# Cross-attention with normalisation, then a permuted feed-forward layer, over eight images

A Trainium2 kernel in raw Bass, and a series of changes to it. Each change is traced through the code, then its result is given.

`plan` gives every stage of every image a time with `put`, and the resulting `order` is the program order that each engine function walks, running only its own stages. Buffers (`R`, `HX`, `RAW`, `FB`, `SM`, the banks of `PP`) pass between stages by tokens: `give` records a semaphore and count as the buffer's last use, and `take` pops only the tokens that earlier-planned stages have given. Each engine waits on the popped tokens and on its producers' counts in `at`, and raises its own semaphore with `then_inc`. Per image the kernel forms `S` products and `y` tiles, normalises, turns the rows and stores them to scratch. The feed-forward stage then gathers rows by `perm`, multiplies up and down with hi/lo float32r halves, and scatters into `outs`.

## The inputs

The reference program's inputs, by name, type and shape:

~~~text
x: float32 [8, 512, 2048]
ctx_4096: float32 [8, 512, 2048]
L0_xattn_Wt: float32 [512, 512]
L0_xattn_Wp: float32 [512, 512]
L0_xattn_Wg: float32 [512, 512]
L0_xattn_Wz: float32 [512, 64]
L0_xattn_gn_w: float32 [512]
L0_xattn_gn_b: float32 [512]
L0_ffn_up: float32 [16, 128, 512]
L0_ffn_down: float32 [16, 512, 128]
L0_ffn_perm: int32 [2048]
~~~

## The kernel

This version passes the check below. Parts that the changes do not touch are left out, as marked.

~~~python
from collections import Counter, defaultdict
from contextlib import ExitStack
import concourse.bass as bass
from concourse import mybir
F32 = mybir.dt.float32
F32R = mybir.dt.float32r
I32 = mybir.dt.int32
U32 = mybir.dt.uint32
ALU = mybir.AluOpType
ACT = mybir.ActivationFunctionType
AXIS = mybir.AxisListType
B = 8
C = 512
D = 2048
P = 128
NT = C // P
W = 512
NQ = D // W
ND = D // P
NM = 4
EPS = 1e-5
NRAW = 3
NFB = 6
TURN = [(15.9, 19.0, 22.3, 25.5)] + [(13.5, 17.7, 22.8, 30.65)] + [(13.5, 17.7, 22.2, 27.8)] + [(13.5, 18.8, 22.6, 27.8)] * 4
SBT = 5
CJ = 4
UPS = (0, 2, 3)
LOCAL = 3
STAGE = {(0, 0): (0, 1), (0, 1): (2, 3), (1, 0): (4, 5), (1, 1): (0, 1)}
S_EARLY = ([(-1 + 0.2 * dt, 0.5 + 0.2 * dt) for dt in range(4)],
           [(2.0, 2.5), (2.25, 2.75), (3.0, 3.25), (3.5, 3.75)])
S_LOAD = (-13, -10, -7, -2.8, -1, 3.2, 4.8, 6.8)
YHEADS = {1: (8, 9), 2: (4, 5, 6, 7)}
S_FIRST = ((-5.9, -4.9, -3.9, -2.9), (-9.9, -7.9, -5.9, -3.9))
S_LATE = {4: 2.55, 5: 2.8, 6: 3.3, 7: 4.4}
def units(i):
    if i == 0:
        return []
    if i == 1:
        return [(h, [0]) for h in range(8, 16)]
    half = [8 * (i % 2) + h for h in range(8)]
    if i == 2:
        half = half[6:] + half[:6]
    ws = [(h, [i - 2, i - 1]) for h in half]
    if i == B - 1:
        rest = [8 * ((i + 1) % 2) + h for h in range(8)]
        ws = ws[:1] + [(h, [i - 1]) for h in rest] + ws[1:] + [(h, [i]) for h in range(ND)]
    return ws
def blocks(i):
    return NT - 2 if i > LOCAL else NT - 1 if i == LOCAL else NT
def sums(i):
    return range(2 if i == LOCAL else 0, 4)
class Counts:
    def __init__(self):
        self.n = Counter()
        self.at = {}
    def up(self, signal, *key, sem=None, by=1):
        sem = sem or signal
        assert (signal, *key) not in self.at, (signal, key)
        self.n[sem] += by
        self.at[(signal, *key)] = (sem, self.n[sem])
        return (sem, self.n[sem])
    def dma(self, signal, *key, sem=None, count=1):
        return self.up(signal, *key, sem=sem, by=16 * count)
def plan():
# ... lines 66 to 70 left out
    def put(t, stage, *a):
        tasks.append((t, len(tasks), stage, a))
    def take(*buffers):
        return [t for k in buffers for t in held.pop(k, [])]
    def give(token, *buffers):
        for k in buffers:
            held[k].append(token)
    def ring(what, size):
        k = nxt[what] % size
        nxt[what] += 1
        return k
    def banks(k):
        return ("PP", k, 0), ("PP", k, 1)
    def parts(i):
        return (1, 2) if i == 0 or i % 2 else (2, 1)
    def s_half(i, dt):
        k = (dt + 2 * (i == 1)) % 4
        return ("R", 0 if k < 2 else parts(i)[0], k % 2)
    def y_unit(i, q):
        u, v = parts(i)
        return u if q % 2 else v
# ... lines 92 to 98 left out
    def s_hi(i, dt):
        free["shi", i, dt] = take(s_half(i, dt))
        slot["half", i, dt] = s_half(i, dt)[1:]
        give(n.up("shi", i, dt), ("raw", slot["s", i, dt // 2]))
        order.append(("s_hi", i, dt))
    def s_lo(i, dt):
        give(n.up("slo", i, dt), ("raw", slot["s", i, dt // 2]))
        order.append(("s_lo", i, dt))
    def s_hh(i, dt, c1):
        if dt == 0:
            free["sb", i, c1] = take(("PP", c1 // 2, c1 % 2))
        order.append(("s_hh", i, dt, c1))
    def s_mm(i, dt, c1):
        t = n.up("smm", i, dt, c1)
        if c1 == NT - 1:
            give(t, s_half(i, dt))
        order.append(("s_mm", i, dt, c1))
    def load_x(i, ct):
        free["x", i, ct] = take(("X", ct))
        n.dma("x", i, ct, sem=f"xin{ct}")
        order.append(("load_x", i, ct))
    def bn_x(i, ct, q):
        n.up("bn1", i, ct, q)
        order.append(("bn_x", i, ct, q))
# ... lines 123 to 128 left out
    def root_x(i):
        free["rs1", i] = take(("rs1",))
        n.up("ve1", i)
        n.up("rs1", i)
        order.append(("root_x", i))
    def load_c(i, q):
        k = slot["c", i, q] = ring("raw", NRAW)
        free["c", i, q] = take(("raw", k))
        n.dma("c", i, q, sem=f"raw{k}")
        order.append(("load_c", i, q))
    def y_hi(i, q):
        u = slot["y", i, q] = y_unit(i, q)
        free["yhi", i, q] = take(("R", u, 0), ("R", u, 1))
        give(n.up("yhi", i, q), ("raw", slot["c", i, q]))
        order.append(("y_hi", i, q))
    def y_lo(i, q):
        give(n.up("ylo", i, q), ("raw", slot["c", i, q]))
        order.append(("y_lo", i, q))
# ... lines 147 to 154 left out
    def add_c(i, q, ct):
        give(n.up("xc", i, q, ct), ("raw", slot["c", i, q]))
        order.append(("add_c", i, q, ct))
# ... lines 158 to 163 left out
    def store_sum(i):
        give(n.dma("vs", i, count=4), ("rowc",))
        order.append(("store_sum", i))
    def spread_sum(i):
        free["sb", i] = take(("FB", SBT))
        n.dma("sb", i, sem="sbt")
        order.append(("spread_sum", i))
    def s_fix(i, c1):
        t = n.up("sfix", i, c1)
        if c1 == NT - 1:
            give(t, ("FB", SBT), ("nmu",))
        order.append(("s_fix", i, c1))
    def s_evh(i, c1):
        if c1 == 0:
            free["sev", i] = take(("R", 0, 0), ("R", 0, 1))
        t = n.up("sevh", i, c1)
        give(t, ("PP", c1 // 2, c1 % 2))
        order.append(("s_evh", i, c1))
    def s_evl(i, c1):
        t = n.up("sevl", i, c1)
        give(t, ("PP", c1 // 2, c1 % 2))
# ... lines 185 to 193 left out
    def y_ev(i, q, pr):
        free["z", i, q, pr] = take(("Z", q, 2 * pr), ("Z", q, 2 * pr + 1))
        give(n.up("yev", i, q, pr), *banks(2 + pr))
        order.append(("y_ev", i, q, pr))
    def bn_y(i, q, ot):
        n.up("bny", i, q, ot)
        order.append(("bn_y", i, q, ot))
    def aggr_y(i):
        free["mvy", i] = take(("mvy",))
        for ot in range(NT + 1):
            n.up("mvy", i, ot)
        order.append(("aggr_y", i))
    def load_wph(i):
        free["wphl", i] = take(("HX",))
        n.dma("wphl", i)
        order.append(("load_wph", i))
# ... lines 210 to 224 left out
    def keep_wg():
        n.dma("wgk", count=2)
        order.append(("keep_wg",))
    def v_mm(i, ot):
# ... lines 229 to 234 left out
        order.append(("v_mm", i, ot))
    def v_att(i, ot):
        if ot == 0:
            free["att", i] = take(("att",))
# ... lines 239 to 243 left out
    def load_ab(r):
        free["ab", r] = take(*[("FB", k) for k in range(2, 6)])
        n.dma("ab", r, count=2)
        order.append(("load_ab", r))
    def ab_hi(r):
        free["abh", r] = take(("HX",))
        n.up("abh", r)
        order.append(("ab_hi", r))
    def ab_lo(r):
# ... lines 253 to 256 left out
        order.append(("ab_lo", r))
    def m_mm(r, e):
        free["mm", r, e] = take(*banks(2), *banks(3))
        t = n.up("mmm", r, e)
# ... lines 261 to 263 left out
    def m_ev(r, e, pr):
        free["mst", r, e, pr] = take(*[("FB", k) for k in STAGE[e, pr]])
        give(n.up("mev", r, e, pr), *banks(2 + pr))
        order.append(("m_ev", r, e, pr))
    def store_m(r, e, pr):
        give(n.dma("mst", 2 * (1 - r) + e, pr, sem=f"mst{e}{pr}"), *[("FB", k) for k in STAGE[e, pr]])
        order.append(("store_m", r, e, pr))
    def m_tile(i, c1):
        return c1 // 2 if i == LOCAL else c1
    def load_m(i, j):
# ... lines 274 to 276 left out
        order.append(("load_m", i, j))
    def s_dot(i, c1, g):
        if (c1, g) == (0, sums(i)[0]):
            free["dot", i] = take(("dot",))
# ... lines 281 to 292 left out
    def g_bank(i):
        return (3, 1) if i == 0 else (1, 1)
    def g_mean_mm(i):
        free["gm", i] = take(("PP", *g_bank(i)))
        give(n.up("gmm", i, 0), ("att",), *([("half",)] if i >= LOCAL else []))
        order.append(("g_mean_mm", i))
    def g_mean(i):
        for what in ("gm", "low", "high", "diff", "square", "sum", "att") if i >= LOCAL else ("gm", "diff", "square", "sum", "att"):
            n.up("gst", i, what)
        order.append(("g_mean", i))
    def g_var_mm(i):
        n.up("gmm", i, 1)
        order.append(("g_var_mm", i))
    def g_var_a(i):
        give(n.up("gst", i, "va"), ("PP", *g_bank(i)))
        n.up("gst", i, "vaa")
        order.append(("g_var_a", i))
    def g_root(i):
        n.up("gpw", i, 0)
        n.up("gpw", i, 1)
        order.append(("g_root", i))
# ... lines 314 to 319 left out
    def mean_x1(i):
# ... lines 321 to 324 left out
        order.append(("mean_x1", i))
    def x1_piece(i, ct, hf):
        t = n.up("x1", i, ct, hf)
        give(t, ("X", ct))
        if (ct, hf) == (NT - 1, 1):
            give(t, ("A",))
        order.append(("x1_piece", i, ct, hf))
    def square_x1(i, ct, hf):
        k = 2 * ct + hf
        if k == 0:
            free["sq", i] = take(("sq",))
        if i < B - 1:
            free["sqj", i, k] = take(*banks(2 + k % 2))
        t = n.up("sq", i, ct, hf)
        if i < B - 1:
            give(t, *banks(2 + k % 2))
        order.append(("square_x1", i, ct, hf))
    def sum_sq(i):
        free["vr", i] = take(("vr",))
        give(n.up("vr", i), ("sq",))
        order.append(("sum_sq", i))
    def root_x1(i):
        free["sd", i] = take(("sd",))
        for k in range(3):
            t = n.up("rs2", i, k)
            if k == 0:
                give(t, ("vr",))
        order.append(("root_x1", i))
    def shift_x1(i):
        free["nm2", i] = take(("nm2",))
        n.up("nm2", i)
        t = n.up("mb", i)
        give(t, ("bc",), ("nm1",))
        order.append(("shift_x1", i))
    def store_sd(i):
        give(n.dma("vq", i, count=4), ("rowd",))
        order.append(("store_sd", i))
    def turn_sd(i):
        free["rowd", i] = take(("rowd",))
        give(n.up("tsd", i), ("sd",))
        order.append(("turn_sd", i))
    def spread_sd(i):
        free["sm", i] = take(("SM", i % 2))
        n.dma("sdmb", i, sem=f"sdmb{i % 2}")
        order.append(("spread_sd", i))
    def xln2(i, ct, half=None):
        t = n.up("xln2", i, ct) if half is None else n.up("xln2", i, ct, half)
        if ct == NT - 1 and half != 0:
            give(t, ("nm2",))
# ... lines 374 to 385 left out
    def store_x(i, q):
        give(n.dma("xg", i, q, sem=f"xg{q}", count=4), *slot["tb", i, q])
        order.append(("store_x", i, q))
# ... lines 389 to 405 left out
    def w_lo(h):
        give(n.up("wlo", h), *raw_w(h))
        order.append(("w_lo", h))
    def keep_w(h):
        give(n.dma("wk", h, sem=f"wk{h % 2}"), ("WW", h % 2, 0), ("WW", h % 2, 1))
        order.append(("keep_w", h))
    def weights(w, j):
        return ("R", parts(1)[1], w - 2) if w in (2, 3) else ("WW", w % 2, j)
    def load_w(w, h, j):
        free["w", w, j] = free["w", w, 0] if w in (2, 3) and j else take(weights(w, j))
        n.dma("w", w, j, sem=f"w{w if w in (2, 3) else w % 2}{j}")
        order.append(("load_w", w, h, j))
# ... lines 418 to 422 left out
    def g_hi(f, b):
        free["ghi", f] = take(("G", f % 2))
        n.up("ghi", f)
        order.append(("g_hi", f, b))
    def g_lo(f, b):
        n.up("glo", f)
        order.append(("g_lo", f, b))
    def resid(f, b):
        n.up("rmul", f)
        give(n.up("radd", f), ("SM", b % 2))
        order.append(("resid", f, b))
    def up_mm(f, p, k, w):
        slot["up", f, p] = k
        free["up", f, p] = take(*banks(k))
# ... lines 437 to 440 left out
        order.append(("up_mm", f, p, w))
    def gelu(f, p, kk, i):
        s = kk % 3
        buf = ("HX",) if s == 2 else ("R", parts(i)[0], s)
# ... lines 445 to 449 left out
    def h_lo(f, p):
        give(n.up("hlo", f, p), *banks(slot["up", f, p]))
        order.append(("h_lo", f, p))
# ... lines 453 to 458 left out
    def add_r(f):
        give(n.up("rr", f), ("PP", 1, f % 2))
        order.append(("add_r", f))
    def scatter(f, b, h):
        k = slot["fb", f]
        give(n.dma("sc", f, sem=f"sc{k}"), ("FB", k))
        order.append(("scatter", f, b, h))
# ... lines 466 to 486 left out
    def wp_hi():
        give(n.up("wph"), ("raw", slot["wp"]))
        order.append(("wp_hi",))
    def wp_lo():
        give(n.up("wpl"), ("raw", slot["wp"]))
        order.append(("wp_lo",))
    def keep_wp():
        give(n.dma("wpk", count=2), ("HX",), ("G", 0), ("G", 1))
        order.append(("keep_wp",))
# ... lines 496 to 502 left out
    def fold_hi(pr):
        n.up("wch", pr)
        order.append(("fold_hi", pr))
    def fold_lo(pr):
        give(n.up("wcl", pr), *banks(2 + pr))
        order.append(("fold_lo", pr))
# ... lines 509 to 513 left out
    put(21.5, keep_wp)
    put(9.5, fold_mm)
    for pr in range(2):
        put(10.5 + 0.1 * pr, fold_hi, pr)
        put(10.7 + 0.1 * pr, fold_lo, pr)
    for k, h in enumerate((10, 11, 12, 13, 14, 15, 0, 1, 2, 3)):
        t = 17 + 1.8 * k
        put(t, load_raw, h)
        put(t + 3.3, w_hi, h)
        put(t + 3.4, w_lo, h)
        put(t + 3.5, keep_w, h)
    base = [0, 36, 88, 156] + [223 + 66 * k for k in range(B - 4)]
    f = 0
    w = 0
    w_used = {}
    kept = []
    for i in range(B):
        s0 = base[i]
        nb = blocks(i)
        local = i >= LOCAL
        y0, v0, f0 = s0 + 16, s0 + 32, s0 + 32 + nb
        first = i == 0
        late = 1.0 if i == 1 else 0
        for k, h in enumerate(YHEADS.get(i, ())):
            put(y0 + (3.6, 5.6)[k // 2] + late, load_raw, h)
            put(y0 + 8.0 + 1.8 * k + late, w_hi, h)
            put(y0 + 8.1 + 1.8 * k + late, w_lo, h)
            put(y0 + 8.2 + 1.8 * k + late if k < len(YHEADS[i]) - 2 else f0 - 2.5, keep_w, h)
        for j in range(8):
            put(s0 + (-9 if (i, j) == (2, 2) else S_LOAD[j] if i > 1 else (-14, -10, -8)[j] if i and j < 3 else 2 * j - (5 if i or j else 10)), load_s, i, j)
# ... lines 544 to 561 left out
        for q, t in enumerate((s0 + 9, s0 + 11, s0 + 13, y0 + 1.5 + late)):
            put(t, load_c, i, q)
        put(s0 + 12.6 if i > LOCAL else y0 + (12.4 if 0 < i < 3 else 4.2), load_wg, i)
        for q, t in enumerate((y0 - 3, y0 + 0.4, y0 + 4.3, y0 + 8.3)):
            put(t, y_hi, i, q)
            put(y0 + 9.15 if i > LOCAL and q == 3 else t + 0.2, y_lo, i, q)
        for q, t in enumerate((y0 - 1, y0 + 1.2, y0 + 2.6, y0 + 4.6)):
            for ct in range(NT):
                put(t + 0.25 * ct + late, row_c, i, q, ct)
                put(y0 - 1.5 + 2.4 * q + 0.5 * ct + 2 * late, add_c, i, q, ct)
        put(y0 + 5.8 + late, sum_c, i)
        put(y0 + 5.9 + late, store_sum, i)
        put(y0 + (7.1 if local else 7.6 + late), spread_sum, i)
        for c1 in range(NT):
            put(y0 + 10.0 + 0.55 * c1 if local else y0 + 11.3 + (0.6 if i < 2 else 0) + 0.6 * c1, s_fix, i, c1)
            put(y0 + 10.25 + 0.55 * c1 if local else y0 + 11.5 + (0.6 if i < 2 else 0) + 0.6 * c1, s_evh, i, c1)
            put(y0 + 10.9 + 0.55 * c1 if local else y0 + 12.2 + (0.6 if i < 2 else 0) + 0.6 * c1, s_evl, i, c1)
            for g in sums(i) if local else ():
                put(y0 + ((13.0, 14.2, 15.3, 16.6) if i == LOCAL else (12.7, 14.2, 15.7, 17.15))[c1] + 0.1 * g, s_dot, i, c1, g)
        if local:
            put(y0 + (17.2 if i == LOCAL else 17.7), dot_sum, i)
            for j, t in enumerate((6.2, 9.0) if i == LOCAL else (4.4, 6.2, 9.3, 13.2)):
                put(y0 + t, load_m, i, j)
        if i == LOCAL:
            put(f0 + 4, keep_wg)
        if i in (LOCAL, LOCAL + 1):
            r = i - LOCAL
            put(s0 + 1.2, load_ab, r)
            put(s0 + 4.0, ab_hi, r)
            put(s0 + 4.3, ab_lo, r)
            for e in range(2):
                put(s0 + 8.85 + 1.2 * e, m_mm, r, e)
                for pr in range(2):
                    t = s0 + 9.25 + 1.2 * (e + pr * e) + 0.05 * pr
                    put(t, m_ev, r, e, pr)
                    put(t + 0.4, store_m, r, e, pr)
        for q in range(NQ):
            for ot in range(NT):
                put(y0 + 4 * q + ot, y_mm, i, q, ot)
            for pr in range(2):
                t = y0 + 4 * q + 2 * pr + (3 if (i, q, pr) == (2, 3, 0) else 2)
                put(t, y_ev, i, q, pr)
                for e in range(2):
                    put(t + 0.6 + 0.5 * e, bn_y, i, q, 2 * pr + e)
        if i:
            put(s0 + 12.5 if i > LOCAL else y0 + 1, load_wph, i)
            put(y0 + 12.1, load_wpl, i)
        for ot in range(nb):
            put(v0 + ot + (0.5 if i and ot == nb - 1 else 0), v_mm, i, ot)
            put(v0 + ot + ((1.4 if i else 0.5) if ot == nb - 1 else 0.95), v_att, i, ot)
        put(v0 + nb - 0.6, aggr_y, i)
        later = 0 < i < B - 1
        gs0 = f0 + (3.9 if later else 0)
        put(gs0 + 1.2, g_mean_mm, i)
        put(gs0 + 1.25, g_mean, i)
        put(gs0 + (2.5 if later else 2.3), g_var_mm, i)
        put(gs0 + (2.55 if later else 2.35), g_var_a, i)
        put(gs0 + (2.6 if later else 2.4), g_root, i)
        put(gs0 + (3.9 if first or later else 5.25), g_var_b, i)
        last = i == B - 1
        for k in range(8):
            ct, hf = k // 2, k % 2
            t = f0 + 5 + 0.8 * k if first else f0 + 3.25 + 2 * (k + 2) if last else base[i + 1] - 0.3 + 0.95 * k
            put(t, x1_piece, i, ct, hf)
            put(t + (1.2 if last else 0.9), square_x1, i, ct, hf)
            if hf and not last:
                put(t + 0.1, load_x, i + 1, ct)
        put(gs0 + (4.1 if first or later else 5.26), mean_x1, i)
        e = f0 + 12 if first else f0 + 22.8 if last else base[i + 1] + 8.6
        put(e, sum_sq, i)
        put(e + 0.1, root_x1, i)
        put(e + 0.9, shift_x1, i)
        put(e + 1.8, turn_sd, i)
        put(e + 1.9, store_sd, i)
        put(f0 + 43 if last else f0 + 29.5 if i == 0 else e + 5, spread_sd, i)
        for ct in range(NT):
            for half in range(2 if last else 0):
                put(e + 1.1 + 1.5 * (4 * half + ct), xln2, i, ct, half)
            if not last:
                put(e + 1.1 + (0.6 if first else 0.9) * ct, xln2, i, ct)
        for q in range(NQ):
            t = base[i + 1] + TURN[i][q] if not last else e + (6.2, 8.9, 12.1, 14.7)[q]
            for ct in range(NT):
                put(t + (0.6 if last else 0.08 if (i, q) == (1, 3) else 0.25) * ct, turn, i, q, ct)
            put(t + 3 if last else base[i + 1] + (32 if i == 1 else 28.8 if i >= LOCAL - 1 else 28.3) if q == NQ - 1 else t + 1.3, store_x, i, q)
        ws = units(i)
        gs = [(b, h, x) for x, (h, bs) in enumerate(ws) for b in bs]
        if 1 < i < B - 1:
            gs[1], gs[2] = gs[2], gs[1]
        end = len(gs)
        for g, (b, h, x) in enumerate(gs):
            lead = f0 + 2 * g
            tg = max(lead - 6.5, v0 - 1)
            if i == 1 and g < 3:
                tg = v0 - 3.6 + 0.1 * g
            elif g == 0:
                tg = y0 + 7.9 if i == 2 else v0 - 3
            elif 1 < i < B - 1 and g == 1:
                tg = y0 + 13.3 if i == 2 else v0 - 2.2
            put(tg, gather, f, b, h, (g + (4 if i > 1 else 0)) % NFB)
            put(lead - (2.45 if g else 3.9 if i == 2 else 3.0), g_hi, f, b)
            put(lead - (2.1 if g else 3.7 if i == 2 else 1.7 if i > LOCAL else 2.8), g_lo, f, b)
            put(lead - 2.05, resid, f, b)
            for p in range(2):
                kk = 2 * g + p
                left = 2 * end - kk
                tu = f0 + (kk - 1 if kk else -1)
                td = f0 + kk + 1.5
                if left < 3:
                    td = f0 + 2 * end + (-0.5 * left if last else (1.5, 0)[left - 1])
                put(tu, up_mm, f, p, UPS[(kk - 2 * end) % 3], w + x)
                put(tu + 0.6, gelu, f, p, kk, i)
                put(tu + 1.2, h_lo, f, p)
                put(td, dn_mm, f, p, w + x)
                w_used[w + x] = (tu + 0.55, td + 0.55)
            put(td + 0.45, add_r, f)
            put(td + 0.6, scatter, f, b, h)
            f += 1
        for x, (h, bs) in enumerate(ws):
            for j in range(2):
                if x < 2 and i < 3:
                    kept.append((w + x, j, h))
                    continue
                if w + x in (2, 3):
                    t = f0 + 0.1 + 0.02 * (2 * x + j)
                else:
                    t = w_used[{4: 0, 5: 1, 6: 4, 7: 5}.get(w + x, w + x - 2)][j]
# ... lines 689 to 697 left out
    def __init__(self, engine, sems):
        self.engine, self.sems, self.seen = engine, sems, {}
    def wait_ge(self, sem, value):
        if self.seen.get(sem, 0) < value:
            self.seen[sem] = value
            self.engine.wait_ge(self.sems[sem], value)
def build(nc, *args):
    with ExitStack() as ctx:
        build_in(nc, ctx, *args)
def build_in(nc, ctx, x, cx, xT, cT, Wt, WpT, Wg, WpS, WgS, WzT, gnw, gnb, up, down, perm, outs):
    def sb(name, shape, dt=F32):
        return ctx.enter_context(nc.sbuf_tensor(name, shape, dt))
    def f32(ap):
        return ap.bitcast(F32)
    order, at, free, slot, total = plan()
    S = {name: ctx.enter_context(nc.semaphore("s_" + name)) for name in total}
    PP = [ctx.enter_context(nc.psum_tensor(f"PP{k}", [P, 2, 512], F32)) for k in range(4)]
    X = sb("X", [P, NT, D])
    Z = sb("Z", [P, NT, D])
    R = [sb(f"R{k}", [P, 8, 512], F32R) for k in range(3)]
    HX = sb("HX", [P, 4, 512], F32R)
    RAW = [sb(f"RAW{k}", [P, 4, 512]) for k in range(NRAW)]
    WC = sb("WC", [P, 2, NT, C], F32R)
    WW = [sb(f"WW{k}", [P, 4, 512], F32R) for k in range(2)]
    GG = sb("GG", [P, 4, 512], F32R)
    G = [GG[:, 2 * k:2 * k + 2, :] for k in range(2)]
    FB = sb("FB", [P, NFB, 512])
    SMM = sb("SMM", [P, 4, 512])
    SM = [SMM[:, 2 * k:2 * k + 2, :].rearrange("p a n -> p (a n)").rearrange("p (r k c) -> p k r c", r=4, k=2)
# ... lines 727 to 758 left out
    xg_d = [nc.dram_tensor(f"xg_scratch{b}", [D, C], F32, kind="Internal") for b in range(B)]
    w_d = nc.dram_tensor("w_scratch", [ND, P, 4, 512], F32, kind="Internal")
    m_d = nc.dram_tensor("m_scratch", [NT, P, 4, C], F32, kind="Internal")
    wg_d = nc.dram_tensor("wg_scratch", [P, 4, 256], F32, kind="Internal")
    wp_d = nc.dram_tensor("wp_scratch", [P, 8, 512], F32, kind="Internal")
    vs_d = nc.dram_tensor("vs_scratch", [B, C], F32, kind="Internal")
    vq_d = nc.dram_tensor("vq_scratch", [B, 4, 2, P], F32, kind="Internal")
    def cols(k):
        return slice(k * W, (k + 1) * W)
    def part(k):
        return slice(k * P, (k + 1) * P)
    def raw_tile(h):
        name, k = slot["rw", h][0]
        return FB[:, k:k + 2, :] if name == "FB" else RAW[k][:, 2 * (h % 2):2 * (h % 2) + 2, :]
    def s_bank(c1):
        return PP[c1 // 2][:, c1 % 2, :]
    def s_tile(i, dt, lo):
        u, h = slot["half", i, dt]
        return R[u][:, 4 * h + 2 * lo:4 * h + 2 * lo + 2, :]
    def s_raw(i, dt):
        return RAW[slot["s", i, dt // 2]][:].rearrange("p (w t) c -> p w t c", w=2)[:, :, dt % 2, :]
# ... lines 780 to 784 left out
    def rows_of(f):
        return FB[:, slot["fb", f], :]
    def w_tile(w):
        return R[2][:, 4 * (w - 2):4 * (w - 2) + 4, :] if w in (2, 3) else WW[w % 2]
    def wpl_unit(i):
        return R[2 if i % 2 else 1] if i else GG
    def wg_tile(i, ot):
        if i > LOCAL:
            return f32(HX[:, 2 * ot:2 * ot + 2, 256:512])
        return (RAW[slot["wg", i]] if i else SMM)[:, ot, :].rearrange("p (s o) -> p s o", s=2)
    def m_part(i, c1, g):
        if i == LOCAL:
            return RAW[slot["m", i, c1 // 2]][:, 2 * (c1 % 2) + g - 2, :]
        return RAW[slot["m", i, c1]][:, g, :]
    def g_bank(i):
        return PP[3][:, 1, :] if i == 0 else PP[1][:, 1, :]
    def tb_tile(i, q):
        name, k = slot["tb", i, q][0]
        t = FB[:, 0:4, :] if name == "FB" else SMM[:] if name == "SM" else RAW[k][:]
        return t.rearrange("p a n -> p (a n)").rearrange("p (b c r) -> p b c r", b=16, c=4)
    def tb_part(i, q, r):
        return tb_tile(i, q)[32 * r:32 * r + 32].rearrange("j b c r -> j b (c r)")
    def xg_rows(i, q, r):
        return xg_d[i][cols(q), part(r)].rearrange("(b j) c -> j b c", j=32)
    def perm_of(h):
        return bass.IndirectOffsetOnAxis(ap=perm_sb[:, h:h + 1].bitcast(U32), axis=0)
    def tensor(eng):
        pe = Passed(eng, S)
        for stage, *a in order:
# ... lines 814 to 830 left out
            elif stage == "s_mm":
# ... lines 832 to 835 left out
                eng.matmul(s_bank(c1), hi[:, 0, part(c1)], lo[:, 1, :], start=False,
                           stop=(dt == ND - 1)).then_inc(S["smm"], 1)
            elif stage == "y_mm":
                i, q, ot = a
# ... lines 840 to 930 left out
    def scalar(eng):
        act = Passed(eng, S)
        for stage, *a in order:
# ... lines 934 to 981 left out
            elif stage == "s_evh":
# ... lines 983 to 988 left out
                eng.activation(R[0][:, c1, :], s_bank(c1), ACT.Identity,
                               scale=rs[:, 0, c1:c1 + 1]).then_inc(S["sevh"], 1)
            elif stage == "square_x1":
                i, ct, hf = a
                k = 2 * ct + hf
                cs = slice(hf * 1024, (hf + 1) * 1024)
                act.wait_ge(*at["nm1", i, 1])
                act.wait_ge(*at["x1", i, ct, hf])
                if k == 0:
                    for t in free["sq", i]:
# ... lines 999 to 1005 left out
                eng.activation(junk, Z[:, ct, cs], ACT.Square, bias=nm1[:, 1, ct:ct + 1], scale=1.0,
                               accum_out=sq[:, ct, hf:hf + 1]).then_inc(S["sq"], 1)
            elif stage == "xln2":
                i, ct, half = a
                cs = slice(0, D) if half is None else slice(half * 1024, (half + 1) * 1024)
                act.wait_ge(*at["rs2", i, 1])
                act.wait_ge(*at["nm2", i])
                act.wait_ge(*at["x1", i, ct, 1])
                eng.activation(Z[:, ct, cs], Z[:, ct, cs], ACT.Identity, bias=nm2[:, ct:ct + 1],
                               scale=rs[:, 1, ct:ct + 1]).then_inc(S["xln2"], 1)
            elif stage == "g_hi":
                f, b = a
# ... lines 1018 to 1029 left out
    def vector(eng):
        dve = Passed(eng, S)
        for stage, *a in order:
            if stage == "constants":
                eng.memset(half[:, 0, :], -0.5).then_inc(S["half"], 1)
                eng.memset(half[:, 1, :], 0.5).then_inc(S["half"], 1)
                eng.memset(avg[:], 0.0).then_inc(S["avg"], 1)
                dve.wait_ge(*at["avg", 0])
                eng.memset(avg[0:64, 0:64], 1.0 / 64).then_inc(S["avg"], 1)
                eng.memset(avg[64:128, 64:128], 1.0 / 64).then_inc(S["avg"], 1)
                eng.memset(every[:], 1.0 / 64).then_inc(S["avg"], 1)
                eng.memset(colc[:], 0.0).then_inc(S["zero"], 1)
                eng.memset(cold[:], 0.0).then_inc(S["zero"], 1)
                eng.memset(Z[:, 0, 1024:1536], 0.0).then_inc(S["bd0"], 1)
            elif stage == "ab_lo":
# ... lines 1045 to 1062 left out
            elif stage == "dot_sum":
# ... lines 1064 to 1068 left out
                for g in sums(i):
                    eng.tensor_tensor_reduce(out=dotj[:, g, :], in0=dot[:, g, :], in1=rs[:, 0, :], scale=1.0, scalar=0.0,
                                             op0=ALU.mult, op1=ALU.add, accum_out=ag[:, g:g + 1]).then_inc(S["dsum"], 1)
            elif stage == "fold_lo":
                pr = a[0]
# ... lines 1074 to 1080 left out
            elif stage == "aggr_x":
# ... lines 1082 to 1088 left out
                for t in free["nmu", i]:
                    dve.wait_ge(*t)
                eng.tensor_scalar(nmu[:], mv1[:, :, 0], -1.0, None, ALU.mult).then_inc(S["nmu"], 1)
            elif stage == "s_lo":
                i, dt = a
# ... lines 1094 to 1108 left out
            elif stage == "sum_c":
# ... lines 1110 to 1112 left out
                for t in free["scol", i]:
                    dve.wait_ge(*t)
                dve.wait_ge(*at["zero", 0])
                if i:
                    dve.wait_ge(*at["sst", i - 1, "total"])
# ... lines 1118 to 1122 left out
                eng.scalar_tensor_tensor(out=scol[:], in0=mv1[:, :, 0], scalar=float(D), in1=colc[:, 0:NT],
                                         op0=ALU.mult, op1=ALU.add).then_inc(S["sst"], 1)
            elif stage == "s_fix":
                i, c1 = a
                dve.wait_ge(*at["smm", i, ND - 1, c1])
                dve.wait_ge(*at["sb", i])
                dve.wait_ge(*at["nmu", i])
# ... lines 1130 to 1165 left out
            elif stage == "g_mean":
# ... lines 1167 to 1176 left out
                dve.wait_ge(*at["gst", i, "diff"])
                eng.tensor_tensor(sm[:, 1, :], sm[:, 0, :], sm[:, 0, :], ALU.mult).then_inc(gst, 1)
                dve.wait_ge(*at["gst", i, "square"])
                eng.tensor_tensor(sm[:, 2, :], sm[:, 1, :], mvy[:, :, 1], ALU.add).then_inc(gst, 1)
                if i >= LOCAL:
                    dve.wait_ge(*at["gst", i, "high"])
                eng.tensor_scalar(sm[:, 3, :], gm[:, 0, :], 64.0, None, ALU.mult).then_inc(gst, 1)
            elif stage == "g_var_a":
                i = a[0]
                gst = S["gst"]
                dve.wait_ge(*at["gmm", i, 1])
                dve.wait_ge(*at["gst", i, "att"])
                eng.tensor_tensor(sm[:, 4, :], g_bank(i)[:, 8:12], sm[:, 3, :], ALU.mult).then_inc(gst, 1)
                dve.wait_ge(*at["gst", i, "va"])
                eng.tensor_tensor(sm[:, 4, :], sm[:, 4, :], sm[:, 3, :], ALU.mult).then_inc(gst, 1)
            elif stage == "g_var_b":
                i = a[0]
                gst = S["gst"]
                dve.wait_ge(*at["gpw", i, 1])
                eng.tensor_tensor(sm[:, 0, :], rs[:, 2, :], sm[:, 3, :], ALU.mult).then_inc(gst, 1)
                dve.wait_ge(*at["gst", i, "r"])
                dve.wait_ge(*at["gw",])
                for t in free["A", i]:
                    dve.wait_ge(*t)
                eng.tensor_tensor(sm[:, 5, :], sm[:, 0, :], gw[:], ALU.mult).then_inc(gst, 1)
                dve.wait_ge(*at["gst", i, "A"])
                eng.tensor_tensor(sm[:, 1, :], gm[:, 1, :], sm[:, 5, :], ALU.mult).then_inc(gst, 1)
                dve.wait_ge(*at["gst", i, "mA"])
                dve.wait_ge(*at["gb",])
# ... lines 1206 to 1208 left out
            elif stage == "mean_x1":
                i = a[0]
                dve.wait_ge(*at["gst", i, "A"])
                for t in free["nm1", i]:
                    dve.wait_ge(*t)
                eng.tensor_tensor(nm1[:, 0, :], sm[:, 5, :], mvy[:, :, 0], ALU.mult).then_inc(S["nm1"], 1)
                dve.wait_ge(*at["nm1", i, 0])
                eng.scalar_tensor_tensor(out=nm1[:, 1, :], in0=scol[:], scalar=-1.0 / D, in1=nm1[:, 0, :],
                                         op0=ALU.mult, op1=ALU.subtract).then_inc(S["nm1"], 1)
            elif stage == "x1_piece":
                i, ct, hf = a
# ... lines 1220 to 1223 left out
                eng.scalar_tensor_tensor(out=Z[:, ct, cs], in0=Z[:, ct, cs], scalar=sm[:, 5, ct:ct + 1],
                                         in1=X[:, ct, cs], op0=ALU.mult, op1=ALU.add).then_inc(S["x1"], 1)
            elif stage == "sum_sq":
                i = a[0]
                dve.wait_ge(*at["sq", i, NT - 1, 1])
                for t in free["vr", i]:
                    dve.wait_ge(*t)
                eng.tensor_reduce(vr[:], sq[:], AXIS.X, ALU.add).then_inc(S["vr"], 1)
            elif stage == "shift_x1":
                i = a[0]
                dve.wait_ge(*at["rs2", i, 1])
                dve.wait_ge(*at["nm1", i, 1])
                for t in free["nm2", i]:
                    dve.wait_ge(*t)
                eng.tensor_tensor(nm2[:], nm1[:, 1, :], rs[:, 1, :], ALU.mult).then_inc(S["nm2"], 1)
                dve.wait_ge(*at["zero", 1])
                if i:
                    dve.wait_ge(*at["tsd", i - 1])
                dve.wait_ge(*at["gst", i, "bc"])
                eng.tensor_tensor(sd[:, 1, :], bc[:], nm1[:, 1, :], ALU.subtract).then_inc(S["mb"], 1)
            elif stage == "turn_sd":
                i = a[0]
                dve.wait_ge(*at["rs2", i, 2])
                dve.wait_ge(*at["mb", i])
                for t in free["rowd", i]:
                    dve.wait_ge(*t)
                eng.transpose(rowd[:], cold[:]).then_inc(S["tsd"], 1)
            elif stage == "turn":
                i, q, ct = a
                dve.wait_ge(*(at["xln2", i, ct] if i < B - 1 else at["xln2", i, ct, q // 2]))
                if ct == 0:
                    for t in free["tb", i, q]:
                        dve.wait_ge(*t)
                eng.transpose(tb_tile(i, q)[:, :, ct, :],
                              Z[:, ct, cols(q)].rearrange("p (b j) -> p b j", j=32)).then_inc(S["tr"], 1)
            elif stage == "g_lo":
                f, b = a
                dve.wait_ge(*at["ghi", f])
# ... lines 1262 to 1274 left out
    def gpsimd(eng):
        pool = Passed(eng, S)
        for stage, *a in order:
            if stage == "wp_lo":
                pool.wait_ge(*at["wph",])
                eng.tensor_tensor(GG[:], RAW[slot["wp"]][:], f32(HX[:]), ALU.subtract).then_inc(S["wpl"], 1)
            elif stage == "load_raw":
                h = a[0]
                for t in free["rw", h]:
                    pool.wait_ge(*t)
                eng.dma_start(raw_tile(h)[:, 0, :], up[h]).then_inc(S[slot["rw", h][1]], 16)
                eng.dma_start(raw_tile(h)[:, 1, :].rearrange("p (t d) -> p t d", t=NM),
                              down[h].rearrange("(t p) d -> p t d", p=P)).then_inc(S[slot["rw", h][1]], 16)
            elif stage == "w_hi":
                h = a[0]
                if h == 11:
                    pool.wait_ge(*at["slo", 0, ND - 1])
                pool.wait_ge(*at["rw", h])
                for t in free["wsp", h]:
                    pool.wait_ge(*t)
                eng.tensor_copy(WW[h % 2][:, 0:4:2, :], raw_tile(h)).then_inc(S["whi"], 1)
            elif stage == "w_lo":
                h = a[0]
                k = h % 2
                pool.wait_ge(*at["whi", h])
                eng.tensor_tensor(WW[k][:, 1:4:2, :], raw_tile(h), f32(WW[k][:, 0:4:2, :]),
                                  ALU.subtract).then_inc(S["wlo"], 1)
            elif stage == "keep_w":
                h = a[0]
                pool.wait_ge(*at["wlo", h])
                eng.dma_start(w_d[h], f32(WW[h % 2][:])).then_inc(S[f"wk{h % 2}"], 16)
            elif stage == "root_x":
                i = a[0]
                pool.wait_ge(*at["mv1", i, NT - 1])
                eng.tensor_scalar(ve[:, 0, :], mv1[:, :, 1], EPS, None, ALU.add).then_inc(S["ve1"], 1)
                pool.wait_ge(*at["ve1", i])
                pool.wait_ge(*at["half", 1])
                for t in free["rs1", i]:
                    pool.wait_ge(*t)
                eng.tensor_tensor(rs[:, 0, :], ve[:, 0, :], half[:, 0, :], ALU.pow).then_inc(S["rs1"], 1)
            elif stage == "root_x1":
                i = a[0]
                pool.wait_ge(*at["vr", i])
                eng.tensor_scalar(ve[:, 1, :], vr[:], 1.0 / D, EPS, ALU.mult, ALU.add).then_inc(S["rs2"], 1)
                pool.wait_ge(*at["rs2", i, 0])
                if i:
                    pool.wait_ge(*at["xln2", i - 1, NT - 1])
                eng.tensor_tensor(rs[:, 1, :], ve[:, 1, :], half[:, 0, :], ALU.pow).then_inc(S["rs2"], 1)
                pool.wait_ge(*at["zero", 1])
                for t in free["sd", i]:
                    pool.wait_ge(*t)
                eng.tensor_tensor(sd[:, 0, :], ve[:, 1, :], half[:, 1, :], ALU.pow).then_inc(S["rs2"], 1)
            elif stage == "g_root":
                i = a[0]
                pool.wait_ge(*at["gst", i, "vaa"])
                eng.tensor_scalar(ve[:, 2, :], sm[:, 4, :], EPS, None, ALU.add).then_inc(S["gpw"], 1)
                pool.wait_ge(*at["gpw", i, 0])
                eng.tensor_tensor(rs[:, 2, :], ve[:, 2, :], half[:, 0, :], ALU.pow).then_inc(S["gpw"], 1)
            elif stage == "gather":
                f, b, h = a
                for t in free["g", f]:
                    pool.wait_ge(*t)
                for q in range(NQ):
                    pool.wait_ge(*at["xg", b, q])
                pool.wait_ge(*at["perm",])
                eng.indirect_dma_start(out=rows_of(f), out_offset=None, in_=xg_d[b][:, :],
                                       in_offset=perm_of(h)).then_inc(S[f"fb{slot['fb', f]}"], 16)
            elif stage == "add_c" and a[0]:
                i, q, ct = a
                pool.wait_ge(*at["c", i, q])
                pool.wait_ge(*at["x", i, ct])
                pool.wait_ge(*at["bn1", i, ct, NQ - 1])
                eng.tensor_tensor(X[:, ct, cols(q)], X[:, ct, cols(q)], RAW[slot["c", i, q]][:, ct, :],
                                  ALU.add).then_inc(S["xc"], 1)
            elif stage == "resid":
                f, b = a
                pool.wait_ge(*at["ghi", f])
                pool.wait_ge(*at["glo", f])
                pool.wait_ge(*at["sdmb", b])
                rows = rows_of(f).rearrange("p (r c) -> p r c", r=4)
                eng.tensor_tensor(rows, rows, SM[b % 2][:, 0],
                                  ALU.mult).then_inc(S["rmul"], 1)
                pool.wait_ge(*at["rmul", f])
                eng.tensor_tensor(rows, rows, SM[b % 2][:, 1],
                                  ALU.add).then_inc(S["radd"], 1)
            elif stage == "scatter":
                f, b, h = a
                pool.wait_ge(*at["rr", f])
                eng.indirect_dma_start(out=outs[b][:, :], out_offset=perm_of(h), in_=rows_of(f),
                                       in_offset=None).then_inc(S[f"sc{slot['fb', f]}"], 16)
    def sync(eng):
        sp = Passed(eng, S)
        for stage, *a in order:
# ... lines 1368 to 1419 left out
            elif stage == "load_wg":
# ... lines 1421 to 1432 left out
                nb = blocks(a[0])
                eng.dma_start(RAW[k][:, 0:nb, :], Wg[0:nb * P, :].rearrange("(t p) o -> p t o", p=P)).then_inc(
                    S[f"raw{k}"], 16)
            elif stage == "keep_wg":
# ... lines 1437 to 1519 left out
def kernel(x, ctx_4096, L0_xattn_Wt, L0_xattn_Wp, L0_xattn_Wg, L0_xattn_Wz, L0_xattn_gn_w, L0_xattn_gn_b,
# ... lines 1521 to 1524 left out
    def twice(w):
        w = np.asarray(w)[256:512].reshape(4, 64, 512)
        return np.concatenate([w, w], axis=1).transpose(1, 0, 2)
# ... lines 1528 to 1537 left out
    for name, a in ins.items():
        a = np.ascontiguousarray(a)
        arrays["in_" + name] = a
        args.append(nc.dram_tensor("in_" + name, a.shape, mybir.dt.from_np(a.dtype), kind="ExternalInput").ap())
    args.append([nc.dram_tensor(f"out_{b}", (2048, 512), F32, kind="ExternalOutput").ap() for b in range(8)])
# ... lines 1543 to 1548 left out
~~~

## The check

Each version is built for the chip and then run in the instruction-level simulator with its race detector on. The run must end, and the outputs must be finite and agree with the reference within bounds. A version can fail by a data race (a PSUM bank conflict among them), a semaphore race, a deadlock, NaN or inf, wrong values, a read of memory that it has not written, or a refusal by the build. The simulator fills memory that was never written with NaN and refuses most reads of bytes that still belong to an earlier tile.

## Change 1, to the kernel above

~~~diff
--- before.py
+++ after.py
@@ -574,10 +574,10 @@
         put(y0 + (7.1 if local else 7.6 + late), spread_sum, i)
         for c1 in range(NT):
             put(y0 + 10.0 + 0.55 * c1 if local else y0 + 11.3 + (0.6 if i < 2 else 0) + 0.6 * c1, s_fix, i, c1)
-            put(y0 + 10.25 + 0.55 * c1 if local else y0 + 11.5 + (0.6 if i < 2 else 0) + 0.6 * c1, s_evh, i, c1)
-            put(y0 + 10.9 + 0.55 * c1 if local else y0 + 12.2 + (0.6 if i < 2 else 0) + 0.6 * c1, s_evl, i, c1)
+            put(y0 + 10.25 + 0.55 * c1 + (0.2 if (i, c1) == (LOCAL, 3) else 0) if local else y0 + 11.5 + (0.6 if i < 2 else 0) + 0.6 * c1, s_evh, i, c1)
+            put(y0 + 10.9 + 0.55 * c1 + (0.2 if (i, c1) == (LOCAL, 3) else 0) if local else y0 + 12.2 + (0.6 if i < 2 else 0) + 0.6 * c1, s_evl, i, c1)
             for g in sums(i) if local else ():
-                put(y0 + ((13.0, 14.2, 15.3, 16.6) if i == LOCAL else (12.7, 14.2, 15.7, 17.15))[c1] + 0.1 * g, s_dot, i, c1, g)
+                put(y0 + ((13.0, 14.2, 15.3, 16.6) if i == LOCAL else (12.7, 14.2, 15.7, 17.25))[c1] + 0.1 * g, s_dot, i, c1, g)
         if local:
             put(y0 + (17.2 if i == LOCAL else 17.7), dot_sum, i)
             for j, t in enumerate((6.2, 9.0) if i == LOCAL else (4.4, 6.2, 9.3, 13.2)):
~~~

This change plans `s_evh` and `s_evl` of block 3 of image `LOCAL` 0.2 later, and `s_dot` of block 3 of the later images 0.1 later. Two things are to be checked: whether `PP[1]` bank 1 is given back by `s_evl` before its next taker is planned, and whether every `s_dot` still precedes `dot_sum` and returns its `RAW` buffer before the next take.

`LOCAL` is 3, so `s0` = 156, `y0` = 172, `v0` = 188 and `f0` = 191. Block 3's `s_fix` is planned at 183.65, `s_evh` now at 184.1 and `s_evl` at 184.75; the last two each `give` `("PP", 1, 1)`. Stages that could take that bank come later: `v_mm` starts at 188, `dn_mm`, whose bank `add_r` returns, at 192.5, `g_mean_mm` at 196.1, and image 4's `s_hh` works on data whose `load_s` starts at 210. The next `take` therefore pops both tokens. The first `s_dot` of block 3 stands at 188.8, after `s_evl`.

For later images `sums(i)` is 0 to 3, so block 3's `s_dot` stages are planned from `y0` + 17.25 to `y0` + 17.55. `dot_sum` follows at `y0` + 17.7. They read `RAW[slot["m", i, c1]]`, loaded at `y0` + 13.2. The next `load_s` stands at `base[i + 1]` - 13, which is `y0` + 37; image 7 has none, and its `turn` stages begin at `f0` + 29. The readers are planned before any later take.

Verdict: it passes the check.

Result: the version passed the check.

## Change 2, to the kernel above

~~~diff
--- before.py
+++ after.py
@@ -608,8 +608,8 @@
             put(y0 + 12.1, load_wpl, i)
         for ot in range(nb):
             put(v0 + ot + (0.5 if i and ot == nb - 1 else 0), v_mm, i, ot)
-            put(v0 + ot + ((1.4 if i else 0.5) if ot == nb - 1 else 0.95), v_att, i, ot)
-        put(v0 + nb - 0.6, aggr_y, i)
+            put(v0 + ot + ((0.52 if i > LOCAL else 1.4 if i else 0.5) if ot == nb - 1 else 0.95), v_att, i, ot)
+        put(v0 + nb - (0.4 if i > LOCAL else 0.6), aggr_y, i)
         later = 0 < i < B - 1
         gs0 = f0 + (3.9 if later else 0)
         put(gs0 + 1.2, g_mean_mm, i)
@@ -660,7 +660,7 @@
                 tg = y0 + 13.3 if i == 2 else v0 - 2.2
             put(tg, gather, f, b, h, (g + (4 if i > 1 else 0)) % NFB)
             put(lead - (2.45 if g else 3.9 if i == 2 else 3.0), g_hi, f, b)
-            put(lead - (2.1 if g else 3.7 if i == 2 else 1.7 if i > LOCAL else 2.8), g_lo, f, b)
+            put(lead - (2.1 if g else 3.7 if i == 2 else 2.15 if i > LOCAL else 2.8), g_lo, f, b)
             put(lead - 2.05, resid, f, b)
             for p in range(2):
                 kk = 2 * g + p
~~~

For images after `LOCAL` this change plans the last `v_att` and the first `g_lo` earlier and `aggr_y` later. Two things are to be checked: whether `v_att` and `aggr_y`, in their new order, still follow their producers and complete `att` and `mvy` before `g_mean`, and whether the vector engine can wait for `ghi` at the new `g_lo` position without a circular wait.

`blocks(i)` is 2 for these images, so `f0` = `v0` + 2 and the last block is `ot` = 1. Its `v_mm` is planned at `v0` + 1.5 and its `v_att` now at `v0` + 1.52, so `v_mm` can only take tokens given before `v_att`. The last `bn_y` stands at `y0` + 17.1, which is `v0` + 1.1, and `aggr_y` at `v0` + 1.6. Both moved stages follow their producers. `g_mean` is planned at `v0` + 7.15 for images 4 to 6 and at `v0` + 3.25 for image 7, after both. The `att` take is made at `ot == 0`, which keeps its time.

The first `gather` stands at `v0` - 3, `g_hi` at `v0` - 1, `g_lo` at `v0` - 0.15 and `resid` at `v0` - 0.05. `gather` waits for `xg`, `perm` and its `free` tokens, and `g_hi` takes `("G", f % 2)`; a `take` returns only tokens of stages planned earlier, and the first `gather` reads image `i - 2`, whose last `store_x` is planned at `base[i - 1]` + 28.8. Every vector stage behind those tokens is therefore ahead of `g_lo` on its queue. `resid`, which waits for `glo`, now stands after it, so no circle forms.

Verdict: it passes the check.

Result: the version passed the check.

## Change 3, to the kernel above

~~~diff
--- before.py
+++ after.py
@@ -580,7 +580,7 @@
                 put(y0 + ((13.0, 14.2, 15.3, 16.6) if i == LOCAL else (12.7, 14.2, 15.7, 17.15))[c1] + 0.1 * g, s_dot, i, c1, g)
         if local:
             put(y0 + (17.2 if i == LOCAL else 17.7), dot_sum, i)
-            for j, t in enumerate((6.2, 9.0) if i == LOCAL else (4.4, 6.2, 9.3, 13.2)):
+            for j, t in enumerate((6.2, 9.0) if i == LOCAL else (4.4, 6.2, 9.0, 13.2)):
                 put(y0 + t, load_m, i, j)
         if i == LOCAL:
             put(f0 + 4, keep_wg)
@@ -590,9 +590,9 @@
             put(s0 + 4.0, ab_hi, r)
             put(s0 + 4.3, ab_lo, r)
             for e in range(2):
-                put(s0 + 8.85 + 1.2 * e, m_mm, r, e)
+                put(s0 + 8.4 + 1.2 * e, m_mm, r, e)
                 for pr in range(2):
-                    t = s0 + 9.25 + 1.2 * (e + pr * e) + 0.05 * pr
+                    t = s0 + 8.8 + 1.2 * (e + pr * e) + 0.05 * pr
                     put(t, m_ev, r, e, pr)
                     put(t + 0.4, store_m, r, e, pr)
         for q in range(NQ):
~~~

This change plans the third `load_m` of images after `LOCAL` 0.3 earlier, and `m_mm`, `m_ev` and `store_m` 0.45 earlier. Two things are to be checked: whether all readers of the `RAW` buffer that `load_m` takes, `y_lo` included, are planned before that take, and whether `PP[2]`, `PP[3]` and the `FB` staging slots have been given back before `m_mm` and `m_ev` take them.

`RAW` is a ring of `NRAW` = 3. In image 4, `y0` is 239: `load_c` for `q` = 3 is planned at `y0` + 1.5, `load_m` 0 at `y0` + 4.4 and `load_m` 1 at `y0` + 6.2, so `load_m` 2 comes round to the buffer of `c` part 3. That buffer's readers include `add_c`, up to `y0` + 7.2, `y_hi` at `y0` + 8.3 and `y_lo` at `y0` + 9.15. `load_m` 2 now stands at `y0` + 9.0.

`take` pops what `held` contains at 248.0. `y_lo` gives its `("raw", slot["c", i, q])` token only at 248.15, so that token is absent from the load's waits. Nothing holds the DMA behind `y_lo`, and it may overwrite `RAW` while `y_lo` reads it.

The second place holds. The last `square_x1` before `m_mm` returns its banks at `s0` + 7.25, against 8.4, and `m_ev` returns them at 8.8 and 8.85 before the second `m_mm` at 9.6. The previous `scatter` is planned at `s0` + 2.1, and `store_m` at 9.2 returns slots 0 and 1 before their reuse at 11.25.

Verdict: it fails with a data race.

Result: the version failed with a data race.

~~~text
RaceCondition: Single-core race (core 0)
WRITE(RAW0) without proper synchronization with prior op READ(RAW0) which is DVE instruction #747, but this WRITE is only synchronized with DVE instructions through #744. The current op is SDMA packets on HWDGE queue of SP (qSPDynamicHW) engines 0,1,2,3,4,5,6,7,8,9,10,11,12,13,14,15 (#316 on engine 0).
Prior Instruction I-13865 : DVE TensorTensor wait:S[s_yhi]>=20 out=[dt.float32r@R2_set+2048:[[4096, 128], [1, 2048]]] in=[dt.float32@RAW0_set:[[2048, 128], [1, 2048]], dt.float32@R2_set:[[4096, 128], [1, 2048]]] op=AluOpType.subtract  update:S[s_ylo]++1
[cut]
~~~

## Change 4, to the kernel above

~~~diff
--- before.py
+++ after.py
@@ -660,7 +660,7 @@
                 tg = y0 + 13.3 if i == 2 else v0 - 2.2
             put(tg, gather, f, b, h, (g + (4 if i > 1 else 0)) % NFB)
             put(lead - (2.45 if g else 3.9 if i == 2 else 3.0), g_hi, f, b)
-            put(lead - (2.1 if g else 3.7 if i == 2 else 1.7 if i > LOCAL else 2.8), g_lo, f, b)
+            put(lead - (2.1 if g else 3.7 if i == 2 else 2.15 if i > LOCAL else 2.8), g_lo, f, b)
             put(lead - 2.05, resid, f, b)
             for p in range(2):
                 kk = 2 * g + p
@@ -669,7 +669,7 @@
                 td = f0 + kk + 1.5
                 if left < 3:
                     td = f0 + 2 * end + (-0.5 * left if last else (1.5, 0)[left - 1])
-                put(tu, up_mm, f, p, UPS[(kk - 2 * end) % 3], w + x)
+                put(tu, up_mm, f, p, UPS[(kk + 1 if last else kk - 2 * end) % 3], w + x)
                 put(tu + 0.6, gelu, f, p, kk, i)
                 put(tu + 1.2, h_lo, f, p)
                 put(td, dn_mm, f, p, w + x)
~~~

This change plans the first `g_lo` of images after `LOCAL` 0.45 earlier and indexes `UPS` by `kk + 1` in the last image. Two things are to be checked: whether the vector engine can wait for `ghi` at the new `g_lo` position without a circular wait, and whether the `PP` pair chosen for each last-image `up_mm` is free of its earlier readers.

For images after `LOCAL`, `f0` = `v0` + 2. The first `gather` is planned at `f0` - 5, `g_hi` at `f0` - 3.0, `g_lo` now at `f0` - 2.15 and `resid` at `f0` - 2.05. `gather` waits for `xg`, `perm` and its `free` tokens, and `g_hi` takes `("G", f % 2)`. A `take` returns only tokens of stages already planned, and the first `gather` reads image `i - 2`, whose last `store_x` is planned at `base[i - 1]` + 28.8, so each vector stage behind these waits is ahead of `g_lo` on that queue. `dve.wait_ge(*at["ghi", f])` can be met, and `resid`, which waits for `glo`, stands behind it.

In image 7 `units` yields 16 + 8 + 16 = 40 row blocks, so `2 * end` is 80. Since -80 leaves 1 modulo 3, `(kk + 1) % 3` equals `(kk - 2 * end) % 3` for every `kk`, and no pair changes. The first two are `PP[2]` at `f0` - 1 and `PP[3]` at `f0`, returned by `y_ev` at `f0` - 4 and `f0` - 2; `PP[0]` comes at `f0` + 1, after the last `v_att` at `f0` + 0.4. `h_lo` returns each pair 1.2 after its `up_mm`, and its reuse comes 3 after.

Verdict: it passes the check.

Result: the version passed the check.

## Change 5, on top of change 1

~~~diff
--- before.py
+++ after.py
@@ -26,6 +26,7 @@
 CJ = 4
 UPS = (0, 2, 3)
 LOCAL = 3
+DEFER = 4
 STAGE = {(0, 0): (0, 1), (0, 1): (2, 3), (1, 0): (4, 5), (1, 1): (0, 1)}
 S_EARLY = ([(-1 + 0.2 * dt, 0.5 + 0.2 * dt) for dt in range(4)],
            [(2.0, 2.5), (2.25, 2.75), (3.0, 3.25), (3.5, 3.75)])
@@ -42,9 +43,12 @@
     if i == 2:
         half = half[6:] + half[:6]
     ws = [(h, [i - 2, i - 1]) for h in half]
+    if i == B - 2:
+        ws = ws[:8 - DEFER]
     if i == B - 1:
         rest = [8 * ((i + 1) % 2) + h for h in range(8)]
-        ws = ws[:1] + [(h, [i - 1]) for h in rest] + ws[1:] + [(h, [i]) for h in range(ND)]
+        older = [(h, [i - 3, i - 2]) for h in rest[8 - DEFER:]]
+        ws = older + ws[:1] + [(h, [i - 1]) for h in rest] + ws[1:] + [(h, [i]) for h in range(ND)]
     return ws
 def blocks(i):
     return NT - 2 if i > LOCAL else NT - 1 if i == LOCAL else NT
@@ -344,15 +348,14 @@
         give(n.up("vr", i), ("sq",))
         order.append(("sum_sq", i))
     def root_x1(i):
-        free["sd", i] = take(("sd",))
-        for k in range(3):
-            t = n.up("rs2", i, k)
-            if k == 0:
-                give(t, ("vr",))
+        give(n.up("rs2", i, 0), ("vr",))
+        n.up("rs2", i, 1)
         order.append(("root_x1", i))
     def shift_x1(i):
         free["nm2", i] = take(("nm2",))
         n.up("nm2", i)
+        free["sd", i] = take(("sd",))
+        n.up("sdv", i)
         t = n.up("mb", i)
         give(t, ("bc",), ("nm1",))
         order.append(("shift_x1", i))
@@ -523,6 +526,7 @@
         put(t + 3.4, w_lo, h)
         put(t + 3.5, keep_w, h)
     base = [0, 36, 88, 156] + [223 + 66 * k for k in range(B - 4)]
+    base[B - 1] -= 4 * DEFER
     f = 0
     w = 0
     w_used = {}
@@ -608,8 +612,8 @@
             put(y0 + 12.1, load_wpl, i)
         for ot in range(nb):
             put(v0 + ot + (0.5 if i and ot == nb - 1 else 0), v_mm, i, ot)
-            put(v0 + ot + ((1.4 if i else 0.5) if ot == nb - 1 else 0.95), v_att, i, ot)
-        put(v0 + nb - 0.6, aggr_y, i)
+            put(v0 + ot + ((0.52 if i > LOCAL else 1.4 if i else 0.5) if ot == nb - 1 else 0.95), v_att, i, ot)
+        put(v0 + nb - (0.4 if i > LOCAL else 0.6), aggr_y, i)
         later = 0 < i < B - 1
         gs0 = f0 + (3.9 if later else 0)
         put(gs0 + 1.2, g_mean_mm, i)
@@ -621,26 +625,26 @@
         last = i == B - 1
         for k in range(8):
             ct, hf = k // 2, k % 2
-            t = f0 + 5 + 0.8 * k if first else f0 + 3.25 + 2 * (k + 2) if last else base[i + 1] - 0.3 + 0.95 * k
+            t = f0 + 5 + 0.8 * k if first else f0 + 7.25 + (0, 2, 6, 8, 10, 14, 16, 18)[k] if last else base[i + 1] - 0.3 + 0.95 * k
             put(t, x1_piece, i, ct, hf)
-            put(t + (1.2 if last else 0.9), square_x1, i, ct, hf)
+            put(t + (1.4 if last else 0.9), square_x1, i, ct, hf)
             if hf and not last:
                 put(t + 0.1, load_x, i + 1, ct)
         put(gs0 + (4.1 if first or later else 5.26), mean_x1, i)
-        e = f0 + 12 if first else f0 + 22.8 if last else base[i + 1] + 8.6
+        e = f0 + 12 if first else f0 + 27.0 if last else base[i + 1] + 8.6
         put(e, sum_sq, i)
         put(e + 0.1, root_x1, i)
-        put(e + 0.9, shift_x1, i)
-        put(e + 1.8, turn_sd, i)
-        put(e + 1.9, store_sd, i)
-        put(f0 + 43 if last else f0 + 29.5 if i == 0 else e + 5, spread_sd, i)
+        put(e + (2.3 if last else 0.9), shift_x1, i)
+        put(e + (2.6 if last else 1.8), turn_sd, i)
+        put(e + (2.7 if last else 1.9), store_sd, i)
+        put(f0 + 59 if last else f0 + 29.5 if i == 0 else base[i + 1] + 44.2 if i == B - 2 else e + 5, spread_sd, i)
         for ct in range(NT):
             for half in range(2 if last else 0):
-                put(e + 1.1 + 1.5 * (4 * half + ct), xln2, i, ct, half)
+                put(e + 3.65 + (0, 2, 6, 8, 10, 14, 16, 18)[4 * half + ct], xln2, i, ct, half)
             if not last:
                 put(e + 1.1 + (0.6 if first else 0.9) * ct, xln2, i, ct)
         for q in range(NQ):
-            t = base[i + 1] + TURN[i][q] if not last else e + (6.2, 8.9, 12.1, 14.7)[q]
+            t = base[i + 1] + TURN[i][q] if not last else e + (12.7, 15.3, 22.3, 24.7)[q]
             for ct in range(NT):
                 put(t + (0.6 if last else 0.08 if (i, q) == (1, 3) else 0.25) * ct, turn, i, q, ct)
             put(t + 3 if last else base[i + 1] + (32 if i == 1 else 28.8 if i >= LOCAL - 1 else 28.3) if q == NQ - 1 else t + 1.3, store_x, i, q)
@@ -660,7 +664,7 @@
                 tg = y0 + 13.3 if i == 2 else v0 - 2.2
             put(tg, gather, f, b, h, (g + (4 if i > 1 else 0)) % NFB)
             put(lead - (2.45 if g else 3.9 if i == 2 else 3.0), g_hi, f, b)
-            put(lead - (2.1 if g else 3.7 if i == 2 else 1.7 if i > LOCAL else 2.8), g_lo, f, b)
+            put(lead - (2.1 if g else 3.7 if i == 2 else 2.15 if i > LOCAL else 2.8), g_lo, f, b)
             put(lead - 2.05, resid, f, b)
             for p in range(2):
                 kk = 2 * g + p
@@ -669,7 +673,7 @@
                 td = f0 + kk + 1.5
                 if left < 3:
                     td = f0 + 2 * end + (-0.5 * left if last else (1.5, 0)[left - 1])
-                put(tu, up_mm, f, p, UPS[(kk - 2 * end) % 3], w + x)
+                put(tu, up_mm, f, p, UPS[(kk + 1 if last else kk - 2 * end) % 3], w + x)
                 put(tu + 0.6, gelu, f, p, kk, i)
                 put(tu + 1.2, h_lo, f, p)
                 put(td, dn_mm, f, p, w + x)
@@ -1237,13 +1241,16 @@
                     dve.wait_ge(*t)
                 eng.tensor_tensor(nm2[:], nm1[:, 1, :], rs[:, 1, :], ALU.mult).then_inc(S["nm2"], 1)
                 dve.wait_ge(*at["zero", 1])
+                for t in free["sd", i]:
+                    dve.wait_ge(*t)
+                eng.tensor_tensor(sd[:, 0, :], ve[:, 1, :], rs[:, 1, :], ALU.mult).then_inc(S["sdv"], 1)
                 if i:
                     dve.wait_ge(*at["tsd", i - 1])
                 dve.wait_ge(*at["gst", i, "bc"])
                 eng.tensor_tensor(sd[:, 1, :], bc[:], nm1[:, 1, :], ALU.subtract).then_inc(S["mb"], 1)
             elif stage == "turn_sd":
                 i = a[0]
-                dve.wait_ge(*at["rs2", i, 2])
+                dve.wait_ge(*at["sdv", i])
                 dve.wait_ge(*at["mb", i])
                 for t in free["rowd", i]:
                     dve.wait_ge(*t)
~~~

This change defers four units of image `B - 2`'s stage to the last stage, retimes it along with `v_att`, `aggr_y` and `g_lo`, and moves `sd[:, 0, :]` to the vector engine. Two things are to be checked: whether `root_x1` rewrites `ve[:, 1, :]` only after the previous image's `sdv` product has read it, and whether `spread_sd` refills each `SM` half only after its last `resid`.

`pool.wait_ge(*at["vr", i])` precedes the rewrite of `ve[:, 1, :]`. `sum_sq` raises `vr` on the vector queue behind the previous image's `shift_x1`, and the Trainium skill's PSUM page calls that queue strict FIFO, so the `sdv` product has read it. For `SM`, image 4's last `resid` is planned at 448.95 before `spread_sd` at 449.2, and image 5's at 496.95 before 498. Both places hold.

`sd[:, 0, :]` now has two writers. The plan's `root_x1` counts two `rs2` increments, but the `gpsimd` branch is untouched and still ends with the `ALU.pow` into `sd[:, 0, :]`, a third increment. In image 0 the vector engine waits for `at["rs2", i, 1]`, count 2, which the write of `rs[:, 1, :]` raises. It then writes `sd[:, 0, :]` itself, and no vector wait before that write covers count 3. Both writers consult the same `zero` and `free["sd", i]`, which cannot order one behind the other.

The surplus increment also makes image 1's planned counts 3 and 4 pass early; image 0 meets the double write first.

Verdict: it fails with a data race.

Result: the version failed with a data race.

~~~text
RaceCondition: Single-core race (core 0)
WRITE(cold) without proper synchronization with prior op WRITE(cold) which is Pool instruction #63, but this WRITE is only synchronized with Pool instructions through #62.
Prior Instruction I-15643 :  PL TensorTensor wait:S[s_zero]>=2 out=[dt.float32@cold_set:[[32, 128], [1, 4]]] in=[dt.float32@ve_set+4:[[12, 128], [1, 4]], dt.float32@half_set+4:[[8, 128], [1, 4]]] op=AluOpType.pow  update:S[s_rs2]++1
Current Instruction I-12770 : DVE TensorTensor wait:S[s_zero]>=2 out=[dt.float32@cold_set:[[32, 128], [1, 4]]] in=[dt.float32@ve_set+4:[[12, 128], [1, 4]], dt.float32@rs_set+4:[[12, 128], [1, 4]]] op=AluOpType.mult  update:S[s_sdv]++1
~~~
